# A change to a kernel

A Trainium2 kernel in Tile for eight cores. Each change is traced through the code before it is run; then its result is given, and at the end why.

## The inputs

From the reference program:

~~~python
kernel_name = 'mk_flamingo_gated_d1_seqx_r4_378b94'
~~~

The reference program's inputs, by name, type and shape, before any split over the cores:

~~~text
x: bfloat16 [16, 256, 256]
ctx_1024: bfloat16 [16, 256, 256]
g_xattn: bfloat16 [1]
g_ffn: bfloat16 [1]
L0_xattn_gamma_media: bfloat16 [256]
L0_xattn_beta_media: bfloat16 [256]
L0_xattn_gamma_lat: bfloat16 [256]
L0_xattn_beta_lat: bfloat16 [256]
L0_xattn_Wq: bfloat16 [256, 1024]
L0_xattn_bq: bfloat16 [1024]
L0_xattn_Wkv: bfloat16 [256, 2048]
L0_xattn_bkv: bfloat16 [2048]
L0_xattn_Wo: bfloat16 [1024, 256]
L0_xattn_bo: bfloat16 [256]
L0_ffn_Wg: bfloat16 [256, 8]
L0_ffn_bg: bfloat16 [8]
L0_ffn_W1: bfloat16 [8, 256, 1024]
L0_ffn_b1: bfloat16 [8, 1024]
L0_ffn_W2: bfloat16 [8, 1024, 256]
L0_ffn_b2: bfloat16 [8, 256]
~~~

## The kernel

This version passes the check below.

~~~python
import numpy as np
from concourse import bass, mybir
from concourse.libnrt import PhysicalAddress, get_dma_mask_from_physical, logical_to_physical_core_id
AF = mybir.ActivationFunctionType
OP = mybir.AluOpType
AX = mybir.AxisListType
BF = mybir.dt.bfloat16
F32 = mybir.dt.float32
F16 = mybir.dt.float16
I32 = mybir.dt.int32
EN = mybir.EngineType
EPS = 1e-5
RMAX = 1e18
H, DH, D, INNER, E, F = 8, 128, 256, 1024, 8, 1024
def input_shard_spec():
    s = (("core_a", "core_b", "hbm"), None, None)
    return {"x": s, "ctx_1024": s}
def kernel(tc, ins, outs):
    nc = tc.nc
    ins = {k: v[(slice(None),) * len(v.shape)] for k, v in ins.items()}
    out = outs[0][:, :, :]
    consts_np = np.concatenate([np.eye(128), np.triu(np.ones((128, 128)), 1),
                                np.tile(np.arange(8), (128, 1))], axis=1).astype(np.float32)
    consts_d = nc.inline_tensor(consts_np, name="consts_c")
    iota1_d = nc.inline_tensor(np.tile(np.arange(1, 513, dtype=np.float16), (128, 1)), name="iota1_c")
    with (
        tc.sbuf_pool(name="const", bufs=1) as cp,
        tc.sbuf_pool(name="work", bufs=2) as wp,
        tc.psum_pool(name="ps", bufs=3) as ps,
        tc.manual_schedule(),
    ):
        Kern(tc, nc, ins, out, cp, wp, ps, consts_d, iota1_d).run()
class Kern:
    def __init__(self, tc, nc, ins, out, cp, wp, ps, consts_d, iota1_d):
        self.tc, self.nc, self.ins, self.out = tc, nc, ins, out
        self.cp, self.wp, self.ps = cp, wp, ps
        self.consts_d, self.iota1_d = consts_d, iota1_d
        self.only = None
        self.side = []
    def big(self):
        return self.ps.tile([128, 2, 256], F32, name="st", tag="st")
    def od(self):
        return self.ps.tile([128, 512], F32, name="od", tag="od", bufs=2)
    def mm(self, shape, dt=F32):
        if self.only is not None:
            v = self.only[:, 0:int(np.prod(shape[1:]))]
            return v.rearrange("p (a c) -> p a c", a=shape[1]) if len(shape) == 3 else v
        return self.ps.tile(shape, dt, name="mm", tag="mm")
    def load(self):
        nc, cp, ins = self.nc, self.cp, self.ins
        sp, act, pool = nc.sync, nc.scalar, nc.gpsimd
        self.xt = [cp.tile([128, 2, D], BF, name=f"xt{b}") for b in range(2)]
        self.ct = [cp.tile([128, 2, D], BF, name=f"ct{b}") for b in range(2)]
        xv = ins["x"].rearrange("b (n p) d -> b p n d", p=128)
        cv = ins["ctx_1024"].rearrange("b (n p) d -> b p n d", p=128)
        sp.dma_start(out=self.xt[0][:], in_=xv[0])
        act.dma_start(out=self.ct[0][:], in_=cv[0])
        consts = cp.tile([128, 264], F32, name="consts")
        sp.dma_start(out=consts[:], in_=self.consts_d[:])
        self.ident, self.tri, self.iota8 = consts[:, 0:128], consts[:, 128:256], consts[:, 256:264]
        rowsA = cp.tile([128, 128], BF, name="rowsA")
        rowsB = cp.tile([128, 128], BF, name="rowsB")
        nc.vector.memset(rowsA[:], 0.0)
        pool.memset(rowsB[:], 0.0)
        self.R = {}
        r0 = 0
        for nm, n, eng in (("L0_xattn_gamma_media", 2, act), ("L0_xattn_beta_media", 2, pool), ("L0_xattn_gamma_lat", 2, act),
                           ("L0_xattn_beta_lat", 2, pool), ("L0_xattn_bq", 8, act)):
            eng.dma_start(out=rowsA[r0:r0 + n, :], in_=ins[nm].rearrange("(n p) -> n p", p=128))
            self.R[nm] = (0, r0)
            r0 += n
        r0 = 0
        for nm, n in (("L0_ffn_b1", 64), ("L0_ffn_b2", 16), ("L0_xattn_bkv", 16)):
            src = ins[nm]
            src = src.flatten() if len(src.shape) > 1 else src
            pool.dma_start(out=rowsB[r0:r0 + n, :], in_=src.rearrange("(n p) -> n p", p=128))
            self.R[nm] = (1, r0)
            r0 += n
        self.rows = (rowsA, rowsB)
        self.wkv = cp.tile([128, 2, 2 * INNER], BF, name="wkv")
        wkv = ins["L0_xattn_Wkv"].rearrange("(k p) n -> p k n", p=128)
        self.wq = cp.tile([128, 2, INNER], BF, name="wq")
        wq = ins["L0_xattn_Wq"].rearrange("(k p) n -> p k n", p=128)
        sp.dma_start(out=self.wkv[:, :, 0:INNER], in_=wkv[:, :, 0:INNER])
        act.dma_start(out=self.wq[:], in_=wq)
        sp.dma_start(out=self.wkv[:, :, INNER:2 * INNER], in_=wkv[:, :, INNER:2 * INNER])
        sp.dma_start(out=self.xt[1][:], in_=xv[1])
        sp.dma_start(out=self.ct[1][:], in_=cv[1])
        self.wo = cp.tile([128, 8, D], BF, name="wo")
        sp.dma_start(out=self.wo[:], in_=ins["L0_xattn_Wo"].rearrange("(k p) n -> p k n", p=128))
        ga = cp.tile([128, 2], BF, name="ga")
        for i, nm in enumerate(("g_xattn", "g_ffn")):
            sp.dma_start(out=ga[:, i:i + 1], in_=ins[nm].rearrange("(o n) -> o n", o=1).broadcast_to([128, 1]))
        self.bob = cp.tile([128, D], BF, name="bob")
        sp.dma_start(out=self.bob[:], in_=ins["L0_xattn_bo"].rearrange("(o n) -> o n", o=1).broadcast_to([128, D]))
        bg = cp.tile([128, E], BF, name="bg")
        sp.dma_start(out=bg[:], in_=ins["L0_ffn_bg"].rearrange("(o n) -> o n", o=1).broadcast_to([128, E]))
        wg = cp.tile([128, 2, E], BF, name="wg")
        sp.dma_start(out=wg[:], in_=ins["L0_ffn_Wg"].rearrange("(k p) n -> p k n", p=128))
        self.iota1 = cp.tile([128, 512], F16, name="iota1")
        sp.dma_start(out=self.iota1[:], in_=self.iota1_d[:])
        self.w1 = [cp.tile([128, 2, F], BF, name=f"w1_{e}") for e in range(E)]
        self.w2 = [cp.tile([128, 8, D], BF, name=f"w2_{e}") for e in range(E)]
        self.identb = cp.tile([128, 128], BF, name="identb")
        pool.tensor_copy(self.identb[:], self.ident)
        self.trib = cp.tile([128, 128], BF, name="trib")
        pool.tensor_copy(self.trib[:], self.tri)
        self.onesb = cp.tile([128, 128], BF, name="onesb")
        pool.memset(self.onesb[:], 1.0)
        self.wgf = cp.tile([128, 2, E], F32, name="wgf")
        pool.tensor_scalar(self.wgf[:], wg[:], 1.0 / (1.0 + 1e-6), None, OP.mult)
        self.wg = wg
        self.mx = [cp.tile([128, 2, 8], F32, name=f"mx{b}") for b in range(2)]
        self.OH = [cp.tile([128, 2, 2, E], F32, name=f"OH{b}") for b in range(2)]
        self.base = [cp.tile([128, E], F32, name=f"base{b}") for b in range(2)]
        self.bgf = cp.tile([128, E], F32, name="bgf")
        pool.tensor_scalar(self.bgf[:], bg[:], 1.0 / (1.0 + 1e-6), None, OP.mult)
        nc.scalar.preload_act_table_set("natural_log_exp_and_others")
        self.ga = ga
        self.tg = cp.tile([128, 2], F32, name="tg")
        self.cols = [cp.tile([128, 128], F32, name=f"cols{t}") for t in range(2)]
        self.kvT = cp.tile([128, 2, 1024], BF, name="kvT")
        self.vv = cp.tile([128, 8, INNER], BF, name="vv", tag="share")
        self.oT = cp.tile([128, H, 512], BF, name="oT")
        self.xr = cp.tile([128, 4, D], F32, name="xr")
        self.x2 = cp.tile([128, 4, D], F32, name="x2")
        self.yT = [cp.tile([128, 2, 768], BF, name=f"yT{b}") for b in range(2)]
        self.ye = [cp.tile([128, 2, 256], BF, name=f"ye{b}") for b in range(2)]
        self.xnb = [cp.tile([128, 2, D], BF, name=f"xnb{b}") for b in range(2)]
        self.pos1 = [cp.tile([128, 2, E], F32, name=f"pos1_{b}") for b in range(2)]
        self.ci = [cp.tile([128, 16], I32, name=f"ci{b}") for b in range(2)]
        self.bad = [cp.tile([128, 1], I32, name=f"bad{b}") for b in range(2)]
        self.rc = [cp.tile([128, 16], F32, name=f"rc{b}") for b in range(2)]
        self.pw = [[cp.tile([128, 2, 2], F32, name=f"{nm}{b}") for nm in ("w12", "s12")] for b in range(2)]
        self.passes = [(b, e) for b in range(2) for e in range(E)]
        self.parts, self.Ps = {}, {}
        self.regs, self.sr, self.P_, self.xs, self.hT = {}, {}, {}, {}, {}
        self.q, self.k, self.S_, self.PT_, self.O_, self.T_ = {}, {}, {}, {}, {}, {}
    def load_expert(self, i):
        e = i // 2
        w, src = (self.w2[e], "L0_ffn_W2") if i % 2 else (self.w1[e], "L0_ffn_W1")
        self.nc.sync.dma_start(out=w[:], in_=self.ins[src][e].rearrange("(k p) n -> p k n", p=128))
    def col(self, nm, i, n=1):
        t, r0 = self.R[nm]
        return self.cols[t][:, r0 + i:r0 + i + n]
    def front_rest(self):
        yield from self.ln_steps(1)
        yield from self.bo_fold()
        yield from self.center_gate()
    def gap(self, n):
        for _ in range(n):
            yield
    def spawn(self, g):
        if self.only is None:
            self.side.append(g)
        else:
            for _ in g:
                pass
    def tick(self, n=1):
        for _ in range(n):
            while self.side:
                g = self.side.pop(0)
                try:
                    next(g)
                    self.side.append(g)
                    break
                except StopIteration:
                    pass
    def drain(self):
        while self.side:
            self.tick()
    def make_cols(self, t):
        nc = self.nc
        pc = self.mm([128, 128], BF)
        nc.tensor.transpose(pc[:], self.rows[t][:], self.identb[:])
        nc.vector.tensor_copy(self.cols[t][:], pc[:])
    def make_tg(self):
        nc, tg = self.nc, self.tg
        nc.scalar.activation(tg[:], self.ga[:], AF.Exp, scale=2.0)
        nc.vector.tensor_scalar(tg[:], tg[:], 1.0, None, OP.add)
        nc.vector.reciprocal(tg[:], tg[:])
        nc.vector.tensor_scalar(tg[:], tg[:], -2.0, 1.0, OP.mult, OP.add)
    def bo_fold(self):
        nc = self.nc
        bvb = self.wp.tile([128, 8, 128], BF, name="bvb", tag="ys")
        nc.gpsimd.tensor_copy(bvb[:], self.col("L0_xattn_bkv", 8, 8)[:, :, None].broadcast_to([128, 8, 128]))
        yield
        p = self.mm([128, D])
        for h in range(H):
            nc.tensor.matmul(p[:], bvb[:, h, :], self.wo[:, h, :], start=h == 0, stop=h == 7)
        t = self.wp.tile([128, D], F32, name="tbo", tag="r", bufs=6)
        nc.vector.tensor_tensor(t[:], p[:], self.bob[:], OP.add)
        yield
        for n in range(4):
            nc.vector.scalar_tensor_tensor(self.xr[:, n, :], t[:], self.tg[:, 0:1], self.xt[n // 2][:, n % 2, :], OP.mult, OP.add)
            if n % 2:
                yield
    def center_gate(self):
        nc = self.nc
        p = self.mm([128, E])
        for k in range(2):
            nc.tensor.matmul(p[:], self.onesb[:], self.wg[:, k, :], start=k == 0, stop=k == 1)
        nc.vector.scalar_tensor_tensor(self.wgf[:], p[:, None, :].broadcast_to([128, 2, E]), -1.0 / D / (1.0 + 1e-6), self.wgf[:],
                                       OP.mult, OP.add)
        yield
    def ln_steps(self, b):
        nc, wp = self.nc, self.wp
        srcs = [(self.xt[b], 0), (self.xt[b], 1), (self.ct[b], 0), (self.ct[b], 1)]
        mv = wp.tile([128, 4, 2], F32, name="mv4")
        for i, (t, n) in enumerate(srcs):
            st = wp.tile([128, 6], F32, name="st6", bufs=4)
            nc.vector.bn_stats(st[:], t[:, n, :])
            yield
            nc.vector.bn_aggr(mv[:, i, :], st[:])
            yield
        rs = wp.tile([128, 4], F32, name="rs4")
        nc.vector.tensor_scalar(rs[:, 0:2], mv[:, 0:2, 1], 1.0 + EPS, EPS * EPS, OP.mult, OP.add)
        yield
        nc.vector.tensor_scalar(rs[:, 2:4], mv[:, 2:4, 1], EPS, None, OP.add)
        yield
        nc.scalar.activation(rs[:], rs[:], AF.Ln)
        nc.scalar.activation(rs[:], rs[:], AF.Exp, scale=-0.5)
        yield
        xh = wp.tile([128, 4, D], BF, name="xh", tag="xn", bufs=1)
        for i, (t, n) in enumerate(srcs):
            nc.vector.tensor_scalar(xh[:, i, :], t[:, n, :], mv[:, i, 0:1], rs[:, i:i + 1], OP.subtract, OP.mult)
            yield
        pt = self.mm([128, 2, 2, 256], BF)
        for w, nm in enumerate(("lat", "media")):
            for k in range(2):
                for i in range(2):
                    nc.tensor.transpose(pt[:, w, k, i * 128:(i + 1) * 128], xh[:, 2 * w + i, k * 128:(k + 1) * 128], self.identb[:])
        for w, nm in enumerate(("lat", "media")):
            for k in range(2):
                o = b * 512 + (256 if nm == "lat" else 0)
                nc.vector.tensor_scalar(self.kvT[:, k, o:o + 256], pt[:, w, k, :], self.col(f"L0_xattn_gamma_{nm}", k),
                                        self.col(f"L0_xattn_beta_{nm}", k), OP.mult, OP.add)
                yield
    def proj_v(self, b, jt, c):
        nc = self.nc
        p = self.mm([128, 512])
        o = b * 512 + jt * 128
        for k in range(2):
            nc.tensor.matmul(p[:], self.kvT[:, k, o:o + 128], self.wkv[:, k, INNER + c * 512:INNER + (c + 1) * 512],
                             start=k == 0, stop=k == 1)
        dst = self.vv[:, 4 * b + jt, c * 512:(c + 1) * 512]
        if jt % 2 == 0 or (b and c):
            nc.scalar.copy(dst, p[:])
        else:
            nc.vector.tensor_copy(dst, p[:])
        self.tick()
    def kproj(self, u):
        nc = self.nc
        b, h = divmod(u, 8)
        k_ = self.wp.tile([128, 512], BF, name="k", bufs=4)
        p = self.mm([128, 512])
        for k in range(2):
            nc.tensor.matmul(p[:], self.wkv[:, k, h * 128:(h + 1) * 128], self.kvT[:, k, b * 512:(b + 1) * 512],
                             start=k == 0, stop=k == 1)
        nc.vector.tensor_copy(k_[:], p[:])
        self.k[u] = k_
        self.tick(2)
    def qproj(self, u):
        nc = self.nc
        b, h = divmod(u, 8)
        q = self.wp.tile([128, 256], BF, name="q", bufs=4)
        p = self.mm([128, 512])
        for k in range(2):
            nc.tensor.matmul(p[:, 0:256], self.wq[:, k, h * 128:(h + 1) * 128], self.kvT[:, k, b * 512 + 256:(b + 1) * 512],
                             start=k == 0, stop=k == 1)
        nc.scalar.activation(q[:], p[:, 0:256], AF.Identity, bias=self.col("L0_xattn_bq", h))
        self.q[u] = q
    def score(self, u, hf):
        nc = self.nc
        q, k_ = self.q[u], self.k[u]
        if hf == 0:
            self.PT_[u] = self.wp.tile([128, 4, 256], BF, name="PT", bufs=4)
        PT = self.PT_[u]
        s = self.big()
        for j in range(2):
            jt = 2 * hf + j
            nc.tensor.matmul(s[:, j, :], k_[:, jt * 128:(jt + 1) * 128], q[:], start=True, stop=True)
        nc.scalar.activation(PT[:, 2 * hf:2 * hf + 2, :], s[:], AF.Exp, scale=DH ** -0.5)
    def add1(self, u):
        t1 = self.wp.tile([128, 2, 256], BF, name="t1", bufs=2)
        PT = self.PT_[u]
        (self.nc.gpsimd if u < 14 else self.nc.vector).tensor_tensor(t1[:], PT[:, 0:2, :], PT[:, 2:4, :], OP.add)
        self.T_[u] = t1
    def add2(self, u):
        t1 = self.T_.pop(u)
        t2 = self.wp.tile([128, 256], BF, name="t2", bufs=2)
        self.nc.vector.tensor_tensor(t2[:], t1[:, 0, :], t1[:, 1, :], OP.add)
        self.S_[u] = t2
        self.tick()
    def av(self, u):
        nc = self.nc
        b, h = divmod(u, 8)
        PT, t2 = self.PT_.pop(u), self.S_.pop(u)
        o = self.od()
        nc.tensor.matmul(o[:, 256:512], self.onesb[:], t2[:], start=True, stop=True)
        for j in range(4):
            nc.tensor.matmul(o[:, 0:256], self.vv[:, 4 * b + j, h * 128:(h + 1) * 128], PT[:, j, :], start=j == 0, stop=j == 3)
        r = self.wp.tile([128, 256], F32, name="r", tag="r", bufs=6)
        nc.scalar.activation(r[:], o[:, 256:512], AF.Ln)
        self.O_[u] = (o, r)
        self.tick()
    def rexp(self, u):
        b, h = divmod(u, 8)
        r = self.O_[u][1]
        self.nc.scalar.activation(r[:], r[:], AF.Exp, scale=-1.0)
        self.nc.sync.dma_start(out=self.rc[b][16 * h:16 * h + 16, :], in_=r[0:1, :])
    def norm(self, u):
        b, h = divmod(u, 8)
        o, r = self.O_.pop(u)
        self.nc.vector.tensor_tensor(self.oT[:, h, b * 256:(b + 1) * 256], o[:, 0:256], r[:], OP.mult)
        self.tick(2)
    def project_out(self, n):
        nc = self.nc
        p = self.mm([128, D])
        for h in range(H):
            nc.tensor.matmul(p[:], self.oT[:, h, n * 128:(n + 1) * 128], self.wo[:, h, :], start=h == 0, stop=h == 7)
        nc.vector.scalar_tensor_tensor(self.x2[:, n, :], p[:], self.tg[:, 0:1], self.xr[:, n, :], OP.mult, OP.add)
    def project_part(self, n):
        p = self.parts[n] = self.mm([128, 512])
        for h in range(H - 1):
            self.nc.tensor.matmul(p[:, 0:D], self.oT[:, h, n * 128:(n + 1) * 128], self.wo[:, h, :], start=h == 0, stop=False)
    def project_rest(self, n):
        nc, p, h = self.nc, self.parts.pop(n), H - 1
        nc.tensor.matmul(p[:, 0:D], self.oT[:, h, n * 128:(n + 1) * 128], self.wo[:, h, :], start=False, stop=True)
        nc.vector.scalar_tensor_tensor(self.x2[:, n, :], p[:, 0:D], self.tg[:, 0:1], self.xr[:, n, :], OP.mult, OP.add)
    def newton(self, rs, v):
        nc, wp = self.nc, self.wp
        nc.vector.tensor_scalar(rs[:].bitcast(I32), v[:].bitcast(I32), -0.5, 1597463007.0, OP.mult, OP.add)
        yield
        nt = wp.tile([128, 2], F32, name="nt2")
        for _ in range(3):
            nc.vector.scalar_tensor_tensor(nt[:], rs[:], -0.5, rs[:], OP.mult, OP.mult)
            yield
            nc.vector.tensor_tensor(nt[:], nt[:], v[:], OP.mult)
            yield
            nc.vector.scalar_tensor_tensor(rs[:], nt[:], 1.5, rs[:], OP.add, OP.mult)
            yield
    def route(self, b):
        nc, wp = self.nc, self.wp
        x2 = self.x2
        mv = wp.tile([128, 2, 2], F32, name="mv2")
        t = self.mm([128, 2, 256])
        for i in range(2):
            st = wp.tile([128, 6], F32, name="st6", bufs=4)
            nc.vector.bn_stats(st[:], x2[:, 2 * b + i, :])
            yield
            for k in range(2):
                nc.tensor.transpose(t[:, k, i * 128:(i + 1) * 128], x2[:, 2 * b + i, k * 128:(k + 1) * 128], self.ident)
            nc.vector.bn_aggr(mv[:, i, :], st[:])
            yield
        xT = wp.tile([128, 2, 256], F32, name="xT", bufs=1)
        nc.scalar.copy(xT[:], t[:])
        v = wp.tile([128, 2], F32, name="ve2")
        nc.vector.tensor_scalar(v[:], mv[:, :, 1], EPS, None, OP.add)
        yield
        rs = wp.tile([128, 2], F32, name="rs2")
        if b == 0:
            nc.scalar.activation(rs[:], v[:], AF.Ln)
            yield from self.gap(2)
            nc.scalar.activation(rs[:], rs[:], AF.Exp, scale=-0.5)
            yield from self.gap(2)
        else:
            yield from self.newton(rs, v)
        g = self.mm([128, 2, E])
        for i in range(2):
            for k in range(2):
                nc.tensor.matmul(g[:, i, :], xT[:, k, i * 128:(i + 1) * 128], self.wgf[:, k, :], start=k == 0, stop=k == 1)
        gs = wp.tile([128, 2, E], F32, name="gs")
        for i in range(2):
            nc.vector.scalar_tensor_tensor(gs[:, i, :], g[:, i, :], rs[:, i:i + 1], self.bgf[:], OP.mult, OP.add)
            yield
        mx, OH, base = self.mx[b], self.OH[b], self.base[b]
        ix = wp.tile([128, 2, 8], mybir.dt.uint32, name="ix")
        for i in range(2):
            nc.vector.max(mx[:, i, :], gs[:, i, :])
            yield
        for i in range(2):
            nc.vector.max_index(ix[:, i, :], mx[:, i, :], gs[:, i, :])
            yield
        ixf = wp.tile([128, 2, 2], F32, name="ixf")
        nc.vector.tensor_copy(ixf[:], ix[:, :, 0:2])
        yield
        nc.vector.tensor_tensor(OH[:], self.iota8[:, None, None, :].broadcast_to([128, 2, 2, E]),
                                ixf[:, :, :, None].broadcast_to([128, 2, 2, E]), OP.is_equal)
        yield
        M = wp.tile([128, 2, E], BF, name="M")
        nc.vector.tensor_tensor(M[:], OH[:, :, 0, :], OH[:, :, 1, :], OP.add)
        yield
        for i in range(2):
            nc.vector.tensor_scalar(self.xnb[b][:, i, :], x2[:, 2 * b + i, :], mv[:, i, 0:1], rs[:, i:i + 1], OP.subtract, OP.mult)
            yield
        yield from self.gap(6 if b else 2)
        C = self.mm([128, 3, E])
        for i in range(2):
            nc.tensor.matmul(C[:, 2, :], self.onesb[:], M[:, i, :], start=i == 0, stop=i == 1)
        nc.tensor.matmul(C[:, 0, :], self.trib[:], M[:, 0, :], start=True, stop=True)
        nc.tensor.matmul(C[:, 1, :], self.onesb[:], M[:, 0, :], start=True, stop=False)
        nc.tensor.matmul(C[:, 1, :], self.trib[:], M[:, 1, :], start=False, stop=True)
        ci = self.ci[b]
        N = wp.tile([128, E], F32, name="N")
        nc.vector.tensor_copy(N[:], C[:, 2, :])
        yield
        nc.vector.tensor_scalar(ci[:, 0:E], C[:, 2, :], 1.0, None, OP.max)
        yield
        inc = wp.tile([128, E], F32, name="inc")
        nc.vector.tensor_tensor_scan(inc[:], self.onesb[:, 0:E], N[:], 0.0, OP.mult, OP.add)
        yield
        nc.vector.scalar_tensor_tensor(self.pos1[b][:], C[:, 0:2, :], 1.0, M[:], OP.add, OP.mult)
        yield
        nc.vector.tensor_tensor(ci[:, 8:16], inc[:], N[:], OP.subtract)
        yield
        nc.vector.tensor_tensor(base[:], inc[:], N[:], OP.subtract)
        yield
    def pairs(self, b):
        nc, wp = self.nc, self.wp
        mx, OH, base = self.mx[b], self.OH[b], self.base[b]
        dw = wp.tile([128, 2], F32, name="dw")
        nc.vector.tensor_tensor(dw[:], mx[:, :, 0], mx[:, :, 1], OP.subtract)
        yield
        w12 = self.pw[b][0]
        nc.scalar.activation(dw[:], dw[:], AF.Tanh, scale=0.5)
        sl = wp.tile([128, 2, E], F32, name="sl")
        nc.vector.tensor_tensor(sl[:], self.pos1[b][:], base[:, None, :].broadcast_to([128, 2, E]), OP.add)
        yield
        nc.vector.tensor_scalar(w12[:, :, 0], dw[:], 0.5, 0.5, OP.mult, OP.add)
        yield
        so = wp.tile([128, 2, 2, E], F32, name="so")
        nc.vector.tensor_tensor(so[:], OH[:], sl[:, :, None, :].broadcast_to([128, 2, 2, E]), OP.mult)
        yield
        nc.vector.tensor_scalar(w12[:, :, 1], dw[:], -0.5, 0.5, OP.mult, OP.add)
        yield
        nc.vector.tensor_reduce(self.pw[b][1][:], so[:], AX.X, OP.add)
        yield
        nc.vector.tensor_scalar(w12[:], w12[:], self.tg[:, 1:2], None, OP.mult)
        self.Ps[b] = wp.tile([128, 2, 512], BF, name="Ps")
        self.make_Pw(b, 0, nc.gpsimd)
        if b == 0:
            self.make_Pw(b, 1, nc.gpsimd)
        yield
    def check_denominators(self, b):
        nc, wp = self.nc, self.wp
        good = wp.tile([128, 2, 16], F32, name="good")
        nc.vector.tensor_scalar(good[:, 0, :], self.rc[b][:], RMAX, None, OP.is_le)
        yield
        nc.vector.tensor_scalar(good[:, 1, :], self.rc[b][:], 1.0 / RMAX, None, OP.is_ge)
        yield
        nc.vector.tensor_tensor(good[:, 0, :], good[:, 0, :], good[:, 1, :], OP.mult)
        yield
        gsum = wp.tile([128, 1], F32, name="gsum")
        nc.vector.tensor_reduce(gsum[:], good[:, 0, :], AX.X, OP.add)
        yield
        gb = wp.tile([128, 1], BF, name="gb")
        nc.vector.tensor_copy(gb[:], gsum[:])
        yield
        yield from self.gap(5)
        p = self.mm([128, 1])
        nc.tensor.matmul(p[:], self.onesb[:], gb[:], start=True, stop=True)
        nc.vector.tensor_scalar(self.bad[b][:], p[:], 2047.5, None, OP.is_lt)
        yield
    def make_Pw(self, b, i, eng):
        w12, s12 = self.pw[b]
        Pw = self.wp.tile([128, 2, 512], BF, name="Pw", bufs=2)
        for c in range(2):
            eng.tensor_scalar(Pw[:, c, :], self.iota1[:], s12[:, i, c:c + 1], w12[:, i, c:c + 1], OP.is_equal, OP.mult)
        eng.tensor_tensor(self.Ps[b][:, i, :], Pw[:, 0, :], Pw[:, 1, :], OP.add)
    def load_regs(self, b):
        nc = self.nc
        _, vals = nc.values_load_multi_w_load_instructions(
            self.ci[b][0:1, 0:E], engines=[EN.PE, EN.Activation, EN.DVE], min_val=1, max_val=256,
            skip_runtime_bounds_check_because="counts over 256 tokens, clamped to at least 1")
        _, bases = nc.values_load_multi_w_load_instructions(
            self.ci[b][0:1, E:2 * E], engines=[EN.DVE], min_val=0, max_val=512,
            skip_runtime_bounds_check_because="exclusive sums of counts that add up to 512")
        return vals, bases
    def moves(self, j):
        nc = self.nc
        b, e = self.passes[j]
        n = self.regs[b][0][e]
        par = 2 * (j % 4)
        r = {}
        one, two, same = [(1, n)], [(1, n), (256, 2)], [(0, n)]
        for nm, eng, shapes in (("pe", nc.tensor, (one, same)), ("a", nc.scalar, (one, two)), ("v", nc.vector, (one, two))):
            r[nm], r[nm + "2"] = eng.shape_register(par), eng.shape_register(par + 1)
            eng.move_shape([r[nm], r[nm + "2"]], list(shapes))
        return r
    def safe_softmax(self, b):
        nc, wp = self.nc, self.wp
        scale = DH ** -0.5
        self.only = self.ps.tile([128, 512], F32, name="mm", tag="mm")
        pt = self.ps.tile([128, 4, 256], BF, name="st", tag="st")
        o = self.od()
        q = wp.tile([128, 256], BF, name="q", bufs=4)
        k_ = wp.tile([128, 512], BF, name="k", bufs=4)
        P = wp.tile([128, 2, 256], BF, name="Pf", tag="t1")
        PT = wp.tile([128, 4, 256], BF, name="PT", bufs=4)
        nm = wp.tile([128, 1], F32, name="nm", bufs=1)
        sm = wp.tile([128, 1], F32, name="sm", bufs=1)
        t, r0 = self.R["L0_xattn_bq"]
        with self.tc.For_i(0, H) as h:
            hs = bass.ds(h * 128, 128)
            s = self.mm([128, 512])
            for k in range(2):
                nc.tensor.matmul(s, self.wkv[:, k, hs], self.kvT[:, k, b * 512:(b + 1) * 512], start=k == 0, stop=k == 1)
            nc.vector.tensor_copy(k_[:], s)
            for k in range(2):
                nc.tensor.matmul(s[:, 0:256], self.wq[:, k, hs], self.kvT[:, k, b * 512 + 256:(b + 1) * 512], start=k == 0, stop=k == 1)
            nc.vector.tensor_scalar(q[:], s[:, 0:256], self.cols[t][:, bass.ds(h + r0, 1)], None, OP.add)
            for it in range(2):
                nc.tensor.matmul(s, q[:, it * 128:(it + 1) * 128], k_[:], start=True, stop=True)
                nc.vector.tensor_reduce(nm[:], s, AX.X, OP.max, negate=True)
                nc.vector.tensor_scalar(nm[:], nm[:], scale, None, OP.mult)
                nc.scalar.activation(P[:], s.rearrange("p (a c) -> p a c", a=2), AF.Exp, bias=nm[:], scale=scale, accum_out=sm[:])
                nc.vector.reciprocal(sm[:], sm[:])
                nc.vector.tensor_scalar(P[:], P[:], sm[:], None, OP.mult)
                for j in range(4):
                    nc.tensor.transpose(pt[:, j, it * 128:(it + 1) * 128], P[:, j // 2, (j % 2) * 128:(j % 2 + 1) * 128], self.identb[:])
            nc.vector.tensor_copy(PT[:], pt[:])
            for j in range(4):
                nc.tensor.matmul(o[:, 0:256], self.vv[:, 4 * b + j, hs], PT[:, j, :], start=j == 0, stop=j == 3)
            nc.vector.tensor_copy(self.oT[:, bass.ds(h, 1), b * 256:(b + 1) * 256].rearrange("p a c -> p (a c)"), o[:, 0:256])
        self.project_out(2 * b)
        self.project_out(2 * b + 1)
        for _ in self.route(b):
            pass
        nc.scalar.preload_act_table_set("silu_and_others")
        self.only = None
    def guard(self, b):
        nc = self.nc
        _, (bad,) = nc.values_load_multi_w_load_instructions(
            self.bad[b][0:1, 0:1], min_val=0, max_val=1, skip_runtime_bounds_check_because="a comparison's result")
        with self.tc.If(bad != 0, preferred_fallthrough_block=True):
            self.safe_softmax(b)
    def onehot(self, j):
        nc, wp = self.nc, self.wp
        b, e = self.passes[j]
        r = self.sr[j] = self.moves(j)
        P = self.P_[j] = wp.tile([128, 2, 256], BF, name="Pm", bufs=3)
        for i in range(2):
            nc.vector.tensor_scalar(P[:, i, :].shape_from_register(r["v"]), self.iota1[:, 0:256].shape_from_register(r["v"]),
                                    self.pos1[b][:, i, e:e + 1], None, OP.is_equal)
            self.tick()
    def gather(self, j):
        nc, wp = self.nc, self.wp
        b, e = self.passes[j]
        r, P = self.sr[j], self.P_.pop(j)
        xg = self.mm([128, 2, 256])
        for k in range(2):
            for i in range(2):
                nc.tensor.matmul(xg[:, k, :].shape_from_register(r["pe"]), self.xnb[b][:, i, k * 128:(k + 1) * 128],
                                 P[:, i, :].shape_from_register(r["pe"]), start=i == 0, stop=i == 1)
        xs = self.xs[j] = wp.tile([128, 2, 256], BF, name="xs", bufs=2)
        nc.vector.tensor_copy(xs[:].shape_from_register(r["v2"]), xg[:].shape_from_register(r["v2"]))
        self.tick()
    def up(self, j):
        nc, wp = self.nc, self.wp
        b, e = self.passes[j]
        r, xs = self.sr[j], self.xs.pop(j)
        hT = self.hT[j] = wp.tile([128, 8, 256], BF, name="hT", bufs=2)
        t, r0 = self.R["L0_ffn_b1"]
        for g in range(4):
            p = self.big()
            fold = g % 2 == 1
            for q in range(2):
                m = 2 * g + q
                o = p[:, q, :]
                if fold:
                    row = r0 + e * 8 + m
                    nc.tensor.matmul(o.shape_from_register(r["pe"]), self.rows[t][:],
                                     self.identb[:, row:row + 1].broadcast_to([128, 256]).shape_from_register(r["pe2"]), start=True, stop=False)
                for k in range(2):
                    nc.tensor.matmul(o.shape_from_register(r["pe"]), self.w1[e][:, k, m * 128:(m + 1) * 128],
                                     xs[:, k, :].shape_from_register(r["pe"]), start=k == 0 and not fold, stop=k == 1)
            if fold:
                nc.scalar.activation(hT[:, 2 * g:2 * g + 2, :].shape_from_register(r["a2"]), p[:].shape_from_register(r["a2"]), AF.Silu)
            else:
                for q in range(2):
                    m = 2 * g + q
                    nc.scalar.activation(hT[:, m, :].shape_from_register(r["a"]), p[:, q, :].shape_from_register(r["a"]), AF.Silu,
                                         bias=self.col("L0_ffn_b1", e * 8 + m))
            yield
    def down(self, j):
        nc = self.nc
        b, e = self.passes[j]
        r, hT = self.sr[j], self.hT.pop(j)
        ye = self.ye[j % 2]
        o = self.od()
        for dm in range(2):
            y = o[:, dm * 256:(dm + 1) * 256]
            for m in range(8):
                nc.tensor.matmul(y.shape_from_register(r["pe"]), self.w2[e][:, m, dm * 128:(dm + 1) * 128],
                                 hT[:, m, :].shape_from_register(r["pe"]), start=m == 0, stop=m == 7)
                if m == 3 or (m == 7 and dm == 0):
                    yield
        for dm in range(2):
            y = o[:, dm * 256:(dm + 1) * 256]
            nc.vector.tensor_scalar(ye[:, dm, :].shape_from_register(r["v"]), y.shape_from_register(r["v"]),
                                    self.col("L0_ffn_b2", e * 2 + dm), None, OP.add)
            self.tick()
        nc.vector.tensor_copy(self.yT[b][:, :, bass.ds(self.regs[b][1][e], 256)], ye[:])
        self.tick()
        yield
    def ffn_pass(self, j, prev=True, ahead=True, hooks={}, late=False):
        up = self.up(j)
        dn = self.down(j - 1) if prev else iter(())
        for g in range(4):
            if late and g == 0:
                self.onehot(j + 1)
            next(up)
            next(dn, None)
            if g == (2 if late else 1) and ahead:
                self.gather(j + 1)
            if g == 2 and ahead and j + 2 < len(self.passes) and not (j + 2 == E):
                self.onehot(j + 2)
            self.tick(2)
            if g in hooks:
                hooks[g]()
        for _ in up:
            pass
        for _ in dn:
            pass
    def ptrans(self, Ps):
        nc, wp = self.nc, self.wp
        pt = self.mm([128, 4, 256], BF)
        for c in range(4):
            for i in range(2):
                nc.tensor.transpose(pt[:, c, i * 128:(i + 1) * 128], Ps[:, i, c * 128:(c + 1) * 128], self.identb[:])
        PsT = wp.tile([128, 4, 256], BF, name="PsT")
        nc.vector.tensor_copy(PsT[:], pt[:])
        return PsT
    def combine(self, b, PsT):
        nc, wp = self.nc, self.wp
        yT = self.yT[b]
        pt = self.mm([128, 4, 256], BF)
        for c in range(4):
            for k in range(2):
                nc.tensor.transpose(pt[:, c, k * 128:(k + 1) * 128], yT[:, k, c * 128:(c + 1) * 128], self.identb[:])
        ys = wp.tile([128, 4, 256], BF, name="ys", tag="ys")
        for c in range(2):
            (nc.scalar.copy if b and c == 0 else nc.vector.tensor_copy)(ys[:, 2 * c:2 * c + 2, :], pt[:, 2 * c:2 * c + 2, :])
        mine = self.cp.tile([128, 2, D], BF, name=f"mine{b}")
        yield
        for i in range(2):
            p = self.mm([128, 512])
            for c in range(4):
                nc.tensor.matmul(p[:, 0:D], PsT[:, c, i * 128:(i + 1) * 128], ys[:, c, :], start=c == 0, stop=c == 3)
            nc.vector.tensor_tensor(mine[:, i, :], p[:, 0:D], self.x2[:, 2 * b + i, :], OP.add)
        self.send(b, mine)
        yield
    def send(self, b, mine):
        tc, nc = self.tc, self.nc
        every = self.every[:, b]
        with tc.collective(replica_groups=[list(range(8))], shared_outs=[every], sems=1, alternate_barrier_sems=True) as cc:
            (recv,) = cc.sems
            for arm in tc.SwitchCoreId([EN.Pool], n=128):
                rank = arm.logical % 8
                first = arm.logical - rank
                root = PhysicalAddress.from_phys(logical_to_physical_core_id(first, 0))
                if rank:
                    mask = get_dma_mask_from_physical(arm.pa.phys, root.phys)
                    cc.remote_dma(every[:, rank], mine[:], remote_sem=recv, pid=root.pnc, routing_id=root.rid, dma_engine_mask=mask)
                else:
                    cc.wait_entry_barrier(synchronizes=[every])
                    total = sum(get_dma_mask_from_physical(logical_to_physical_core_id(first + r, 0), root.phys).bit_count() for r in range(1, 8))
                    cc.wait_inc(recv, total, acquire=[every])
        ov = self.out.rearrange("(r c) (n p) d -> c p r n d", c=2, p=128)
        nc.sync.dma_start(out=ov[b][:, 0], in_=mine[:])
        for n in range(2):
            nc.sync.dma_start(out=ov[b][:, 1:8, n, :], in_=every[:, 1:8, n, :])
    def run(self):
        nc = self.nc
        self.load()
        for b in range(2):
            nc.gpsimd.memset(self.yT[b][:].rearrange("p k n -> p (k n)").bitcast(mybir.dt.uint32), 0)
            nc.gpsimd.memset(self.ye[b][:].rearrange("p k n -> p (k n)").bitcast(mybir.dt.uint32), 0)
        def step(*gens):
            for g in gens:
                next(g, None)
        ln0 = self.ln_steps(0)
        for _ in range(14):
            step(ln0)
        self.make_cols(0)
        for _ in ln0:
            pass
        vq = [(0, jt, c) for c in range(2) for jt in range(4)] + [(1, jt, c) for c in range(2) for jt in range(4)]
        for u in range(-3, 16):
            if u + 3 < 16:
                self.load_expert(u + 3)
            if u >= 0:
                self.add2(u)
            if 0 <= u + 1 < 16:
                self.add1(u + 1)
            if 0 <= u + 2 < 16:
                self.score(u + 2, 0)
            if u >= 1:
                self.rexp(u - 1)
            if 0 <= u + 2 < 16:
                self.score(u + 2, 1)
            if u + 3 < 16:
                self.kproj(u + 3)
            if u >= 1:
                self.norm(u - 1)
            if u + 3 < 16:
                self.qproj(u + 3)
            for _ in range(0 if u == -3 else 2 if u < 0 else 1):
                if vq:
                    self.proj_v(*vq.pop(0))
            if u >= 0:
                self.av(u)
            if u == -2:
                self.make_tg()
                self.make_cols(1)
                self.side.append(self.front_rest())
            if u == 4:
                pass
            if u == 8:
                self.drain()
                self.project_out(0)
                self.project_out(1)
                self.side.append(self.route(0))
            if u == 10:
                self.side.append(self.check_denominators(0))
        for n in (2, 3):
            self.project_part(n)
        self.drain()
        self.rexp(15)
        nc.scalar.preload_act_table_set("silu_and_others")
        PsT = {}
        self.guard(0)
        self.norm(15)
        for n in (2, 3):
            self.project_rest(n)
        self.regs[0] = self.load_regs(0)
        self.onehot(0)
        self.onehot(1)
        self.gather(0)
        self.side.append(self.route(1))
        self.side.append(self.pairs(0))
        def tr(b):
            PsT[b] = self.ptrans(self.Ps[b])
        for j in range(2 * E):
            hooks = {}
            if j == 3:
                self.side.append(self.check_denominators(1))
            if j == E - 2:
                self.drain()
                self.guard(1)
                self.every = self.cp.tile([128, 2, 8, 2, D], BF, name="every", tag="share")
                nc.gpsimd.memset(self.every[:].rearrange("p b r n d -> p (b r n d)").bitcast(mybir.dt.uint32), 0)
                self.side.append(self.pairs(1))
            if j == E - 1:
                self.regs[1] = self.load_regs(1)
                hooks[0] = lambda: tr(0)
            if j == E + 4:
                hooks[1] = lambda: self.make_Pw(1, 1, nc.vector)
            if j == E + 1:
                c0 = self.combine(0, PsT[0])
                hooks[2] = lambda: next(c0)
            if j == E + 2:
                hooks[2] = lambda: next(c0)
            if j == 2 * E - 1:
                hooks[1] = lambda: tr(1)
            self.ffn_pass(j, prev=j > 0, ahead=j + 1 < 2 * E, hooks=hooks, late=j == E - 1)
        for _ in self.down(2 * E - 1):
            pass
        for _ in self.combine(1, PsT[1]):
            pass
~~~

## The check

Each version is built for the chip and then run in the instruction-level simulator with its race detector on. The run must end, and the outputs must be finite and agree with the reference within bounds. A version can fail by a data race, a semaphore race, a deadlock, NaN or inf, wrong values, a read of memory that it has not written, or a refusal by the build. The simulator fills memory that was never written with NaN and refuses most reads of bytes that still belong to an earlier tile. Tile gives a tile its slot at its first write; tiles of one tag take their slots in the order in which the code first writes them, while other ready work may be reordered; a deadlock over slots is found when the kernel is built.

## Change 1, to the kernel above

~~~diff
--- before.py
+++ after.py
@@ -1,3 +1,4 @@
+import ml_dtypes
 import numpy as np
 from concourse import bass, mybir
 from concourse.libnrt import PhysicalAddress, get_dma_mask_from_physical, logical_to_physical_core_id
@@ -19,8 +20,9 @@
     nc = tc.nc
     ins = {k: v[(slice(None),) * len(v.shape)] for k, v in ins.items()}
     out = outs[0][:, :, :]
-    consts_np = np.concatenate([np.eye(128), np.triu(np.ones((128, 128)), 1),
-                                np.tile(np.arange(8), (128, 1))], axis=1).astype(np.float32)
+    consts_np = np.concatenate([np.eye(128), np.tile(np.arange(8), (128, 1))], axis=1).astype(np.float32)
+    bits_np = np.concatenate([np.eye(128), np.triu(np.ones((128, 128)), 1)], axis=1).astype(ml_dtypes.bfloat16)
+    bits_d = nc.inline_tensor(bits_np, name="bits_c")
     consts_d = nc.inline_tensor(consts_np, name="consts_c")
     iota1_d = nc.inline_tensor(np.tile(np.arange(1, 513, dtype=np.float16), (128, 1)), name="iota1_c")
     with (
@@ -29,12 +31,12 @@
         tc.psum_pool(name="ps", bufs=3) as ps,
         tc.manual_schedule(),
     ):
-        Kern(tc, nc, ins, out, cp, wp, ps, consts_d, iota1_d).run()
+        Kern(tc, nc, ins, out, cp, wp, ps, consts_d, iota1_d, bits_d).run()
 class Kern:
-    def __init__(self, tc, nc, ins, out, cp, wp, ps, consts_d, iota1_d):
+    def __init__(self, tc, nc, ins, out, cp, wp, ps, consts_d, iota1_d, bits_d):
         self.tc, self.nc, self.ins, self.out = tc, nc, ins, out
         self.cp, self.wp, self.ps = cp, wp, ps
-        self.consts_d, self.iota1_d = consts_d, iota1_d
+        self.consts_d, self.iota1_d, self.bits_d = consts_d, iota1_d, bits_d
         self.only = None
         self.side = []
     def big(self):
@@ -55,17 +57,17 @@
         cv = ins["ctx_1024"].rearrange("b (n p) d -> b p n d", p=128)
         sp.dma_start(out=self.xt[0][:], in_=xv[0])
         act.dma_start(out=self.ct[0][:], in_=cv[0])
-        consts = cp.tile([128, 264], F32, name="consts")
-        sp.dma_start(out=consts[:], in_=self.consts_d[:])
-        self.ident, self.tri, self.iota8 = consts[:, 0:128], consts[:, 128:256], consts[:, 256:264]
+        bits = cp.tile([128, 256], BF, name="bits")
+        sp.dma_start(out=bits[:], in_=self.bits_d[:])
+        self.identb, self.trib = bits[:, 0:128], bits[:, 128:256]
         rowsA = cp.tile([128, 128], BF, name="rowsA")
         rowsB = cp.tile([128, 128], BF, name="rowsB")
         nc.vector.memset(rowsA[:], 0.0)
         pool.memset(rowsB[:], 0.0)
         self.R = {}
         r0 = 0
-        for nm, n, eng in (("L0_xattn_gamma_media", 2, act), ("L0_xattn_beta_media", 2, pool), ("L0_xattn_gamma_lat", 2, act),
-                           ("L0_xattn_beta_lat", 2, pool), ("L0_xattn_bq", 8, act)):
+        for nm, n, eng in (("L0_xattn_gamma_media", 2, sp), ("L0_xattn_beta_media", 2, act), ("L0_xattn_gamma_lat", 2, sp),
+                           ("L0_xattn_beta_lat", 2, act), ("L0_xattn_bq", 8, act)):
             eng.dma_start(out=rowsA[r0:r0 + n, :], in_=ins[nm].rearrange("(n p) -> n p", p=128))
             self.R[nm] = (0, r0)
             r0 += n
@@ -86,6 +88,9 @@
         sp.dma_start(out=self.wkv[:, :, INNER:2 * INNER], in_=wkv[:, :, INNER:2 * INNER])
         sp.dma_start(out=self.xt[1][:], in_=xv[1])
         sp.dma_start(out=self.ct[1][:], in_=cv[1])
+        consts = cp.tile([128, 136], F32, name="consts")
+        sp.dma_start(out=consts[:], in_=self.consts_d[:])
+        self.ident, self.iota8 = consts[:, 0:128], consts[:, 128:136]
         self.wo = cp.tile([128, 8, D], BF, name="wo")
         sp.dma_start(out=self.wo[:], in_=ins["L0_xattn_Wo"].rearrange("(k p) n -> p k n", p=128))
         ga = cp.tile([128, 2], BF, name="ga")
@@ -101,10 +106,6 @@
         sp.dma_start(out=self.iota1[:], in_=self.iota1_d[:])
         self.w1 = [cp.tile([128, 2, F], BF, name=f"w1_{e}") for e in range(E)]
         self.w2 = [cp.tile([128, 8, D], BF, name=f"w2_{e}") for e in range(E)]
-        self.identb = cp.tile([128, 128], BF, name="identb")
-        pool.tensor_copy(self.identb[:], self.ident)
-        self.trib = cp.tile([128, 128], BF, name="trib")
-        pool.tensor_copy(self.trib[:], self.tri)
         self.onesb = cp.tile([128, 128], BF, name="onesb")
         pool.memset(self.onesb[:], 1.0)
         self.wgf = cp.tile([128, 2, E], F32, name="wgf")
@@ -225,6 +226,7 @@
         for i, (t, n) in enumerate(srcs):
             nc.vector.tensor_scalar(xh[:, i, :], t[:, n, :], mv[:, i, 0:1], rs[:, i:i + 1], OP.subtract, OP.mult)
             yield
+        yield from self.gap(4)
         pt = self.mm([128, 2, 2, 256], BF)
         for w, nm in enumerate(("lat", "media")):
             for k in range(2):
@@ -236,6 +238,46 @@
                 nc.vector.tensor_scalar(self.kvT[:, k, o:o + 256], pt[:, w, k, :], self.col(f"L0_xattn_gamma_{nm}", k),
                                         self.col(f"L0_xattn_beta_{nm}", k), OP.mult, OP.add)
                 yield
+    def ln_first(self):
+        nc, wp = self.nc, self.wp
+        srcs = [(self.xt[0], 0), (self.xt[0], 1), (self.ct[0], 0), (self.ct[0], 1)]
+        mv = wp.tile([128, 4, 2], F32, name="mv4")
+        sts = [wp.tile([128, 6], F32, name="st6", bufs=4) for _ in srcs]
+        def stats(i):
+            t, n = srcs[i]
+            nc.vector.bn_stats(sts[i][:], t[:, n, :])
+        def aggr(i):
+            nc.vector.bn_aggr(mv[:, i, :], sts[i][:])
+        stats(0)
+        stats(1)
+        aggr(0)
+        stats(2)
+        aggr(1)
+        stats(3)
+        aggr(2)
+        rs = wp.tile([128, 4], F32, name="rs4")
+        nc.vector.tensor_scalar(rs[:, 0:2], mv[:, 0:2, 1], 1.0 + EPS, EPS * EPS, OP.mult, OP.add)
+        aggr(3)
+        nc.vector.tensor_scalar(rs[:, 2:4], mv[:, 2:4, 1], EPS, None, OP.add)
+        nc.scalar.activation(rs[:], rs[:], AF.Ln)
+        nc.scalar.activation(rs[:], rs[:], AF.Exp, scale=-0.5)
+        self.make_cols(0)
+        xh = wp.tile([128, 4, D], BF, name="xh", tag="xn", bufs=1)
+        for w, nm in enumerate(("lat", "media")):
+            pt = self.mm([128, 2, 256], BF)
+            for i in range(2):
+                t, n = srcs[2 * w + i]
+                nc.vector.tensor_scalar(xh[:, 2 * w + i, :], t[:, n, :], mv[:, 2 * w + i, 0:1], rs[:, 2 * w + i:2 * w + i + 1],
+                                        OP.subtract, OP.mult)
+                for k in range(2):
+                    nc.tensor.transpose(pt[:, k, i * 128:(i + 1) * 128], xh[:, 2 * w + i, k * 128:(k + 1) * 128], self.identb[:])
+            o = 0 if w else 256
+            for k in range(2):
+                ga, be = self.col(f"L0_xattn_gamma_{nm}", k), self.col(f"L0_xattn_beta_{nm}", k)
+                if w and k:
+                    nc.vector.tensor_scalar(self.kvT[:, k, o:o + 256], pt[:, k, :], ga, be, OP.mult, OP.add)
+                else:
+                    nc.scalar.activation(self.kvT[:, k, o:o + 256], pt[:, k, :], AF.Identity, bias=be, scale=ga)
     def proj_v(self, b, jt, c):
         nc = self.nc
         p = self.mm([128, 512])
@@ -320,10 +362,13 @@
         for h in range(H):
             nc.tensor.matmul(p[:], self.oT[:, h, n * 128:(n + 1) * 128], self.wo[:, h, :], start=h == 0, stop=h == 7)
         nc.vector.scalar_tensor_tensor(self.x2[:, n, :], p[:], self.tg[:, 0:1], self.xr[:, n, :], OP.mult, OP.add)
-    def project_part(self, n):
-        p = self.parts[n] = self.mm([128, 512])
-        for h in range(H - 1):
-            self.nc.tensor.matmul(p[:, 0:D], self.oT[:, h, n * 128:(n + 1) * 128], self.wo[:, h, :], start=h == 0, stop=False)
+    def project_part(self, hs):
+        for n in (2, 3):
+            if n not in self.parts:
+                self.parts[n] = self.mm([128, 512])
+            p = self.parts[n]
+            for h in hs:
+                self.nc.tensor.matmul(p[:, 0:D], self.oT[:, h, n * 128:(n + 1) * 128], self.wo[:, h, :], start=h == 0, stop=False)
     def project_rest(self, n):
         nc, p, h = self.nc, self.parts.pop(n), H - 1
         nc.tensor.matmul(p[:, 0:D], self.oT[:, h, n * 128:(n + 1) * 128], self.wo[:, h, :], start=False, stop=True)
@@ -468,15 +513,16 @@
         for c in range(2):
             eng.tensor_scalar(Pw[:, c, :], self.iota1[:], s12[:, i, c:c + 1], w12[:, i, c:c + 1], OP.is_equal, OP.mult)
         eng.tensor_tensor(self.Ps[b][:, i, :], Pw[:, 0, :], Pw[:, 1, :], OP.add)
+    def load_vals(self, b):
+        return self.nc.values_load_multi_w_load_instructions(
+            self.ci[b][0:1, 0:E], engines=[EN.PE, EN.Activation, EN.DVE], min_val=1, max_val=256,
+            skip_runtime_bounds_check_because="counts over 256 tokens, clamped to at least 1")[1]
+    def load_bases(self, b):
+        return self.nc.values_load_multi_w_load_instructions(
+            self.ci[b][0:1, E:2 * E], engines=[EN.DVE], min_val=0, max_val=512,
+            skip_runtime_bounds_check_because="exclusive sums of counts that add up to 512")[1]
     def load_regs(self, b):
-        nc = self.nc
-        _, vals = nc.values_load_multi_w_load_instructions(
-            self.ci[b][0:1, 0:E], engines=[EN.PE, EN.Activation, EN.DVE], min_val=1, max_val=256,
-            skip_runtime_bounds_check_because="counts over 256 tokens, clamped to at least 1")
-        _, bases = nc.values_load_multi_w_load_instructions(
-            self.ci[b][0:1, E:2 * E], engines=[EN.DVE], min_val=0, max_val=512,
-            skip_runtime_bounds_check_because="exclusive sums of counts that add up to 512")
-        return vals, bases
+        return [self.load_vals(b), self.load_bases(b)]
     def moves(self, j):
         nc = self.nc
         b, e = self.passes[j]
@@ -588,19 +634,17 @@
         b, e = self.passes[j]
         r, hT = self.sr[j], self.hT.pop(j)
         ye = self.ye[j % 2]
-        o = self.od()
         for dm in range(2):
-            y = o[:, dm * 256:(dm + 1) * 256]
+            y = self.od()[:, 0:256]
             for m in range(8):
                 nc.tensor.matmul(y.shape_from_register(r["pe"]), self.w2[e][:, m, dm * 128:(dm + 1) * 128],
                                  hT[:, m, :].shape_from_register(r["pe"]), start=m == 0, stop=m == 7)
+                if m == 7:
+                    nc.vector.tensor_scalar(ye[:, dm, :].shape_from_register(r["v"]), y.shape_from_register(r["v"]),
+                                            self.col("L0_ffn_b2", e * 2 + dm), None, OP.add)
+                    self.tick()
                 if m == 3 or (m == 7 and dm == 0):
                     yield
-        for dm in range(2):
-            y = o[:, dm * 256:(dm + 1) * 256]
-            nc.vector.tensor_scalar(ye[:, dm, :].shape_from_register(r["v"]), y.shape_from_register(r["v"]),
-                                    self.col("L0_ffn_b2", e * 2 + dm), None, OP.add)
-            self.tick()
         nc.vector.tensor_copy(self.yT[b][:, :, bass.ds(self.regs[b][1][e], 256)], ye[:])
         self.tick()
         yield
@@ -680,12 +724,7 @@
         def step(*gens):
             for g in gens:
                 next(g, None)
-        ln0 = self.ln_steps(0)
-        for _ in range(14):
-            step(ln0)
-        self.make_cols(0)
-        for _ in ln0:
-            pass
+        self.ln_first()
         vq = [(0, jt, c) for c in range(2) for jt in range(4)] + [(1, jt, c) for c in range(2) for jt in range(4)]
         for u in range(-3, 16):
             if u + 3 < 16:
@@ -709,6 +748,8 @@
             for _ in range(0 if u == -3 else 2 if u < 0 else 1):
                 if vq:
                     self.proj_v(*vq.pop(0))
+            if u >= 14:
+                self.project_part(range(5) if u == 14 else (5,))
             if u >= 0:
                 self.av(u)
             if u == -2:
@@ -724,20 +765,20 @@
                 self.side.append(self.route(0))
             if u == 10:
                 self.side.append(self.check_denominators(0))
-        for n in (2, 3):
-            self.project_part(n)
+        self.project_part((6,))
         self.drain()
         self.rexp(15)
         nc.scalar.preload_act_table_set("silu_and_others")
         PsT = {}
         self.guard(0)
         self.norm(15)
+        self.regs[0] = [self.load_vals(0), None]
+        self.onehot(0)
         for n in (2, 3):
             self.project_rest(n)
-        self.regs[0] = self.load_regs(0)
-        self.onehot(0)
+        self.gather(0)
+        self.regs[0][1] = self.load_bases(0)
         self.onehot(1)
-        self.gather(0)
         self.side.append(self.route(1))
         self.side.append(self.pairs(0))
         def tr(b):
~~~

### Trace

1. The hunks in order:
 - Import `ml_dtypes`; DRAM constant `bits_d` (bf16 identity and triangle); `consts` narrows to 136 columns.
 - `bits` [128,256] BF replaces the tiles `identb` and `trib`; the pool copies go.
 - The rowsA loads move to the sp/act queues; the `consts` DMA is issued later.
 - `ln_steps` gets `gap(4)`; `ln_first` replaces the stepped `ln_steps(0)`.
 - `project_part` takes a list of heads and holds two "mm" PSUM tiles across calls; it is now called at u=14, at u=15 and after the loop.
 - `load_regs` is split in two.
 - `down` takes one "od" tile per `dm`.
 - The start of the FFN is reordered.

2. Constants. Is each new name written before its first read? `bits` is filled by `sp.dma_start(out=bits[:], in_=self.bits_d[:])`, bf16 to bf16, so no cast is asked of a HWDGE queue. `self.identb` is now an access pattern; its uses `[:]` and `[:, row:row+1].broadcast_to(...)` are still slices of 128 columns. `self.ident` and `self.iota8` read 0:128 and 128:136 of a 136-column tile. `tri` has no remaining reader. This closes.

3. `ln_first`. `st6` has bufs=4 and four tiles are made; each `aggr(i)` follows its `stats(i)`. `rs[:, 0:2]` needs aggr 0 and 1, and `rs[:, 2:4]` needs aggr 3; both precede in code. `make_cols(0)` runs before the first `col` read. The ScalarE evacuation uses `scale=ga, bias=be`, per-partition [128,1] operands; the Trainium skill's ScalarE page allows pointer operands for both. Three mm tiles are made in turn (`pc`, `pt`, `pt`), each with its readers following. Columns: lat goes to 256:512 and media to 0:256, as `o` had it. This closes.

4. `gap(4)` in `ln_steps(1)`. Could `kvT` for b=1 now be read before it is written? Its yields are 8 (stats), 2, 1, 4 (xh), 4 (gap), 4 (kvT): the last write comes in step 23. `front_rest` is appended at the end of u=-2. Ticks: u=-1 gives 2+2=4; u=0 gives add2 1, kproj 2, proj_v 1, av 1 =5; u=1 and u=2 give 7 each, with norm. The sum is 23 by the end of u=2. `proj_v(1,...)` is ninth in `vq`: two at each of u=-2 and u=-1, then one per u, so it comes at u=4. `kproj(8)` comes at u=5. This closes.

5. `project_part` data. At u=14 it reads heads 0..4 of b=1, units 8..12; `norm(13)` has just been issued. At u=15 head 5 is unit 13; after the loop head 6 is unit 14, whose norm ran at u=15. Accumulation: `start=h == 0` once per tile, each tile in a bank of its own. The data order closes.

6. `project_part` slots. Tag "mm" has bufs=3. From u=14 until `project_rest`, after the loop, `parts[2]` and `parts[3]` hold two slots. Who else wants "mm" in that span? `qproj` and `kproj` end at u=12, and `proj_v` ends at u=11. The side generators `route(0)` and `check_denominators(0)` remain. Can they need two slots at once?

7. Yields of `route(0)`: stats and aggr 1-4; `v` 5; Ln gap 6-7; Exp gap 8-9; `gs` 10-11; max 12-13; max_index 14-15; `ixf` 16; `OH` 17; `M` 18; `xnb` 19-20; gap(2) 21-22. Step 23 makes `C = self.mm([128, 3, E])` and reads it for `N`; step 24 reads it for `ci`; step 25 is `inc`; step 26 is its last read, `self.pos1[b][:], C[:, 0:2, :]`. `C` is live from step 23 to step 26.
 Yields of `check_denominators(0)`: three for `good`, `gsum` 4, `gb` 5, gap(5) 6-10; step 11 makes `p = self.mm([128, 1])` and reads it at once into `bad`.

8. Ticks, with the rotation of `self.side`. At u=8 `drain()` empties the list, then route is appended at the end of that trip.
 - u=9: add2 1, kproj 2, norm 2, proj_v 1, av 1 =7; route 7.
 - u=10: 7; route 14. Then check is appended, with route at the front.
 - u=11: 7, starting with route; route 18, check 3.
 - u=12: no proj_v, 6, starting with check; check 6, route 21.
 - u=13: no kproj, 4; check 8, route 23. `C` is now written.
 - u=14: add2 and norm, 3 ticks; check 9, route 24, check 10. Then `project_part(range(5))` first-writes `parts[2]` and `parts[3]`. Three mm tiles are now live: `C`, `parts[2]`, `parts[3]`. `av(14)` ticks once: route 25, `inc`, which does not touch `C`.
 - u=15: `add2(15)` ticks: check takes step 11 and asks for `p`.

9. Who can free a slot for `p`? The parts are released only after `project_rest`, whose matmuls come later on PE. `C` is released after the `pos1` instruction of route step 26, which is issued by the next tick, in `norm(14)`, later on the vector queue. The vector instruction `nc.vector.tensor_scalar(self.bad[b][:], p[:], ...)` stands before it. The kernel opens `tc.manual_schedule()`, and the Trainium skill's PSUM page says that VectorE's queue is strict FIFO. So the matmul into `p` waits for `C`'s release; the release waits for the `pos1` read; that read stands behind `bad`; `bad` waits for the matmul. The cycle closes. In the version before, no part was held at u=15, so `p` found a free slot and `C` was read one tick later; that agrees with its passing.

10. Could another order escape? It would need the `pos1` read hoisted over `bad`, which manual scheduling in code order does not do. Issuing `C`'s matmuls sooner would not help either, as its last reader is the late one.

11. Remaining places. `down`: two "od" tiles, each read by its `tensor_scalar` right after m==7; the generator still yields three times inside and once at the end. `regs[0]` is `[vals, None]` until `load_bases(0)`; `onehot(0)` and `gather(0)` use only `regs[0][0]`, and `down(0)` comes in pass 1. `gather(0)` takes its mm after both `project_rest` calls. These close.

12. The only fault found is the slot cycle of steps 8-9, fixed by counted ticks rather than by timing. The forecast is a deadlock over the three "mm" slots, found when the kernel is built.

Verdict before the run: it deadlocks (chance of passing: 6 in 100).

### Result

The version deadlocked.

~~~text
concourse.bass_interp.DeadlockException: Deadlock detected!
Tile mm_1010 (needed by I-1011, InstMatmult from kernel.py::507) is waiting for a slot of tag 'mm' (without tag= or offset=, a tile's tag is its name) of pool 'ps' (bufs=3); all of that tag's slots are held by mm_970, mm_986, mm_992.
If the tiles on a line above must be live at the same time, raise bufs= for their tag or give some of them another tag.
Core 0, ins I-1012, InstTensorScalarPtr from kernel.py::508 deadlocked waiting for instruction I-1011, InstMatmult from kernel.py::507 to complete in instruction I-1012
Core 0, ins I-1015, InstTensorTensor from kernel.py::357 deadlocked waiting for instruction I-1012, InstTensorScalarPtr from kernel.py::508 to start in instruction I-1015
Core 0, ins I-1016, InstTensorScalarPtr from kernel.py::458 deadlocked waiting for instruction I-1015, InstTensorTensor from kernel.py::357 to start in instruction I-1016
Core 0, ins I-1017, InstTensorTensor from kernel.py::460 deadlocked waiting for instruction I-1016, InstTensorScalarPtr from kernel.py::458 to start in instruction I-1017
Core 0, ins I-1018, InstMatmult from kernel.py::371 deadlocked waiting for instruction I-1011, InstMatmult from kernel.py::507 to start in instruction I-1018
Core 0, ins I-1019, InstMatmult from kernel.py::371 deadlocked waiting for instruction I-1018, InstMatmult from kernel.py::371 to start in instruction I-1019
Core 0, ins I-1021, InstMatmult from kernel.py::342 deadlocked waiting for instruction I-1019, InstMatmult from kernel.py::371 to start in instruction I-1021
Core 0, ins I-1022, InstMatmult from kernel.py::344 deadlocked waiting for instruction I-1021, InstMatmult from kernel.py::342 to start in instruction I-1022
Core 0, ins I-1023, InstMatmult from kernel.py::344 deadlocked waiting for instruction I-1021, InstMatmult from kernel.py::342 to start in instruction I-1023
Core 0, ins I-1023, InstMatmult from kernel.py::344 deadlocked waiting for ins
~~~

## Trying a fix

Steps 8 and 9 found it: `mm_1010` is `p` of `check_denominators(0)`; `mm_970`, `mm_986` and `mm_992` are `C` and the two parts. I-1012 (`bad`) waits for I-1011 and holds up I-1016, likely the `pos1` read. A repair must put `p` behind that read.

~~~diff
--- before.py
+++ after.py
@@ -503,5 +503,5 @@
         nc.vector.tensor_copy(gb[:], gsum[:])
         yield
-        yield from self.gap(5)
+        yield from self.gap(5 if b else 6)
         p = self.mm([128, 1])
         nc.tensor.matmul(p[:], self.onesb[:], gb[:], start=True, stop=True)
~~~

With one more gap, the check of block 0 spends its eleventh step on nothing in `add2(15)`. In `norm(14)` the first tick runs route step 26, the last read of `C`, and the second makes `p`, so its slot is freed by an earlier vector instruction. Block 1 keeps its gap. The margin is a single tick; the remaining risk is a later fault in the untested FFN start or in `down`, whose slots recount cleanly. Chance of passing: 88 in 100.

The patched version passed the check.

The run confirms that one more gap for block 0 breaks the cycle, with both parts still written at u=14; the patched version was not run on a chip. Counted back from line 503 of the patch's hunk, line 458 is the `pos1` read, so I-1016 is that read. The patch cures the fault; `p` and `bad` come one step of their generator later, which is two ticks, because the two generators take turns. "A repair must put `p` behind that read" is too strong: making `p` before the parts are written would do as well. The order still rests on counted ticks.

## Why change 1 failed

The rule is in the message: a tile waits until a slot of its tag is free. Under `tc.manual_schedule()` the vector instructions keep the order of the code, so the last reader of `C`, placed behind `bad`, cannot release the slot that the matmul before `bad` wants. Before the change the parts were written only after the loop, so `C` and `p` could be live together with one slot to spare.

On a chip. The build stops while the instructions are being ordered, so no program exists and nothing reaches a chip.

The trace in hindsight. Steps 8 and 9 decided it, and they hold on a recount.

Step 6 is false where it says the "side generators `route(0)` and `check_denominators(0)` remain" as the other users: `guard(0)` stands before `project_rest`, and `safe_softmax` takes one more "mm" tile, `self.only`. That makes three with the parts, so it fits once the generators are drained. Step 3 is incomplete where it names only aggr 3 for `rs[:, 2:4]`; aggr 2 is needed too, and it also precedes in code.

No second fault was named, and the patched version passed without showing one. The failing run settles the doubt of step 10: nothing hoisted the `pos1` read over `bad`.

To carry over. When a change makes tiles live across later steps, count the slots of their tag against every other user in that span, the generators still being ticked by tick number, and check that some held tile can be released: under `tc.manual_schedule()` its last reader must not stand, in its engine's queue, behind the instruction that wants the slot, nor behind one that waits for that instruction.
